# Finish phase, MLP pipeline: layer-1 group order, per-group layer-2 waits on the first activations, and layer 3 of the previous chunk spread between layer-2 groups

A Trainium2 kernel in raw Bass, reviewed for correctness before it was run.

## The reference

~~~python
import numpy as np
import jax
import jax.numpy as jnp
def _softmax(x, axis=-1):
    return jax.nn.softmax(x, axis=axis)
def _gelu(x):
    return jax.nn.gelu(x, approximate=True)
def _silu(x):
    return jax.nn.silu(x)
def _sigmoid(x):
    return jax.nn.sigmoid(x)
def _layernorm(x, axis=-1, eps=1e-05):
    m = jnp.mean(x, axis=axis, keepdims=True)
    v = jnp.var(x, axis=axis, keepdims=True)
    return (x - m) / jnp.sqrt(v + eps)
def _scatter_add(tgt, idx, src, axis=0):
    return tgt.at[idx].add(src)
def _segment_sum(src, seg, n):
    return jax.ops.segment_sum(src, seg, n)
kernel_name = 'mk_gnn_ffn_d1_gnn_r8_6ff0ff'
def setup_inputs(seed: int=0):
    np.random.seed(seed)
    _w = jnp.asarray
    def _rec_inputs():
        import jax
        import jax.numpy as jnp
        _gk = jax.random.key(seed)
        x = -0.0002117 + 1 * jax.random.normal(jax.random.fold_in(_gk, 1), (6250, 512), jnp.float32)
        src = jax.random.randint(jax.random.fold_in(_gk, 2), (100000,), 0, 6250, jnp.int32)
        dst = jnp.minimum((6250 * jax.random.uniform(jax.random.fold_in(_gk, 3), (100000,)) ** 2.0).astype(jnp.int32), 49999)
        _o = jnp.argsort(dst, stable=True)
        src = src[_o]
        dst = dst[_o]
        edge_attr_8 = jax.random.uniform(jax.random.fold_in(_gk, 12), (100000, 8), jnp.float32, 0.0, 1)
        return (x, src, dst, edge_attr_8)
    x, src, dst, edge_attr_8 = _rec_inputs()
    def _L0_gnn_setup():
        import jax, jax.numpy as jnp
        import numpy as np
        N = 6250
        E = 100000
        IN_DIM = 512
        OUT_DIM = 64
        NUM_HEADS = 8
        NEG_SLOPE = 0.2
        key = jax.random.key(seed)
        ks = jax.random.split(key, 8)
        feat = jax.random.normal(ks[0], (N, IN_DIM), dtype=jnp.float32)
        dist = jax.random.uniform(ks[1], (E, NUM_HEADS), dtype=jnp.float32)
        src = jax.random.randint(ks[2], (E,), 0, N, dtype=jnp.int32)
        dst = jax.random.randint(ks[3], (E,), 0, N, dtype=jnp.int32)
        W = jax.random.normal(ks[4], (NUM_HEADS * OUT_DIM, IN_DIM), dtype=jnp.float32) / np.sqrt(IN_DIM)
        b = jax.random.normal(ks[5], (NUM_HEADS * OUT_DIM,), dtype=jnp.float32) * 0.01
        w_att_src = jax.random.normal(ks[6], (NUM_HEADS, OUT_DIM), dtype=jnp.float32)
        w_att_dst = jax.random.normal(ks[7], (NUM_HEADS, OUT_DIM), dtype=jnp.float32)
        return {'feat': feat, 'dist': dist, 'src': src, 'dst': dst, 'W': W, 'b': b, 'w_att_src': w_att_src, 'w_att_dst': w_att_dst}
    _L0_gnn_all = _L0_gnn_setup()
    _L0_gnn_in = {k: v for k, v in _L0_gnn_all.items() if k in ('W', 'b', 'w_att_src', 'w_att_dst')}
    del _L0_gnn_all
    def _L0_ffn_setup():
        import jax, jax.numpy as jnp
        import numpy as np
        MARK_AX, OP_ADD, OP_SUB = (0, 1, 2)
        ALU_LO, ALU_HI = (16, 32)
        AX_CARRY_LO, AX_CARRY_HI = (48, 64)
        OPCODE_BASE = 80
        OUTPUT_LO, OUTPUT_HI, CARRY = (128, 144, 160)
        NIB_A, NIB_B, OP_START = (0, 1, 10)
        RESULT, CARRY_OUT = (100, 101)
        GE_POS, GE_DIM = (8, 160)
        OPC_ADD, OPC_SUB = (25, 26)
        B, S, D = (8, 512, 512)
        def _decode_nibble(x, base):
            return jnp.argmax(x[..., base:base + 16] > 0.5, axis=-1).astype(x.dtype)
        def _pipeline(h, W, b):
            for i in range(3):
                h = jnp.einsum('bspd,od->bspo', h, W[i]) + b[i]
                if i < 2:
                    h = jax.nn.relu(h)
            return h
        key = jax.random.key(seed)
        kx, k1, k2, k3, k4 = jax.random.split(key, 5)
        x_bd = jax.random.uniform(kx, (B, S, D), dtype=jnp.float32)
        Wa = jax.random.normal(k1, (3, GE_DIM, GE_DIM), dtype=jnp.float32) * 0.05
        ba = jax.random.normal(k2, (3, GE_DIM), dtype=jnp.float32) * 0.05
        Ws = jax.random.normal(k3, (3, GE_DIM, GE_DIM), dtype=jnp.float32) * 0.05
        bs = jax.random.normal(k4, (3, GE_DIM), dtype=jnp.float32) * 0.05
        return {'x_bd': x_bd, 'Wa': Wa, 'ba': ba, 'Ws': Ws, 'bs': bs}
    _L0_ffn_all = _L0_ffn_setup()
    _L0_ffn_in = {k: v for k, v in _L0_ffn_all.items() if k in ('Wa', 'ba', 'Ws', 'bs')}
    del _L0_ffn_all
    return {'x': x, 'src': src, 'dst': dst, 'edge_attr_8': edge_attr_8, 'L0_gnn_W': _L0_gnn_in['W'], 'L0_gnn_b': _L0_gnn_in['b'], 'L0_gnn_w_att_src': _L0_gnn_in['w_att_src'], 'L0_gnn_w_att_dst': _L0_gnn_in['w_att_dst'], 'L0_ffn_Wa': _L0_ffn_in['Wa'], 'L0_ffn_ba': _L0_ffn_in['ba'], 'L0_ffn_Ws': _L0_ffn_in['Ws'], 'L0_ffn_bs': _L0_ffn_in['bs']}
def reference(x, src, dst, edge_attr_8, L0_gnn_W, L0_gnn_b, L0_gnn_w_att_src, L0_gnn_w_att_dst, L0_ffn_Wa, L0_ffn_ba, L0_ffn_Ws, L0_ffn_bs):
    import jax
    import jax.numpy as jnp
    def _L0_gnn_ref(feat, dist, src, dst, W, b, w_att_src, w_att_dst):
        import jax, jax.numpy as jnp
        import numpy as np
        N = 6250
        E = 100000
        IN_DIM = 512
        OUT_DIM = 64
        NUM_HEADS = 8
        NEG_SLOPE = 0.2
        h = jax.nn.leaky_relu(feat @ W.T + b, negative_slope=NEG_SLOPE)
        h = h.reshape(N, NUM_HEADS, OUT_DIM)
        e_src = jnp.sum(h * w_att_src, axis=-1)
        e_dst = jnp.sum(h * w_att_dst, axis=-1)
        e = jax.nn.leaky_relu(e_src[src] + e_dst[dst], negative_slope=NEG_SLOPE)
        m = jax.ops.segment_max(e, dst, num_segments=N)
        ex = jnp.exp(e - m[dst])
        s = jax.ops.segment_sum(ex, dst, num_segments=N)
        a = ex / s[dst] * dist
        msg = h[src] * a[:, :, None]
        out = jax.ops.segment_sum(msg, dst, num_segments=N)
        return out.reshape(N, NUM_HEADS * OUT_DIM)
    def _L0_ffn_ref(x_bd, Wa, ba, Ws, bs):
        import jax, jax.numpy as jnp
        import numpy as np
        MARK_AX, OP_ADD, OP_SUB = (0, 1, 2)
        ALU_LO, ALU_HI = (16, 32)
        AX_CARRY_LO, AX_CARRY_HI = (48, 64)
        OPCODE_BASE = 80
        OUTPUT_LO, OUTPUT_HI, CARRY = (128, 144, 160)
        NIB_A, NIB_B, OP_START = (0, 1, 10)
        RESULT, CARRY_OUT = (100, 101)
        GE_POS, GE_DIM = (8, 160)
        OPC_ADD, OPC_SUB = (25, 26)
        B, S, D = (8, 512, 512)
        def _decode_nibble(x, base):
            return jnp.argmax(x[..., base:base + 16] > 0.5, axis=-1).astype(x.dtype)
        def _pipeline(h, W, b):
            for i in range(3):
                h = jnp.einsum('bspd,od->bspo', h, W[i]) + b[i]
                if i < 2:
                    h = jax.nn.relu(h)
            return h
        x = x_bd
        Bsz, seq, _ = x.shape
        x_ge = jnp.zeros((Bsz, seq, GE_POS, GE_DIM), dtype=x.dtype)
        x_ge = x_ge.at[..., 0, NIB_A].set(_decode_nibble(x, ALU_LO))
        x_ge = x_ge.at[..., 1, NIB_A].set(_decode_nibble(x, ALU_HI))
        x_ge = x_ge.at[..., 0, NIB_B].set(_decode_nibble(x, AX_CARRY_LO))
        x_ge = x_ge.at[..., 1, NIB_B].set(_decode_nibble(x, AX_CARRY_HI))
        x_ge = x_ge.at[..., :, OP_START + OPC_ADD].set(x[..., OPCODE_BASE + OPC_ADD][..., None])
        x_ge = x_ge.at[..., :, OP_START + OPC_SUB].set(x[..., OPCODE_BASE + OPC_SUB][..., None])
        mark = x[..., MARK_AX] > 0.5
        m_add = mark & (x[..., OP_ADD] > 0.5)
        m_sub = mark & ~(x[..., OP_ADD] > 0.5) & (x[..., OP_SUB] > 0.5)
        active = (m_add | m_sub).astype(x.dtype)
        y_add = _pipeline(x_ge, Wa, ba)
        y_sub = _pipeline(x_ge, Ws, bs)
        y = jnp.where(m_add[..., None, None], y_add, jnp.where(m_sub[..., None, None], y_sub, x_ge))
        res_lo = jnp.clip(jnp.round(y[..., 0, RESULT]), 0, 15).astype(jnp.int32)
        res_hi = jnp.clip(jnp.round(y[..., 1, RESULT]), 0, 15).astype(jnp.int32)
        oh_lo = jax.nn.one_hot(res_lo, 16, dtype=x.dtype) * active[..., None]
        oh_hi = jax.nn.one_hot(res_hi, 16, dtype=x.dtype) * active[..., None]
        carry = (jnp.round(y[..., 1, CARRY_OUT]) > 0.5).astype(x.dtype) * active
        out = x
        out = out.at[..., OUTPUT_LO:OUTPUT_LO + 16].add(2.0 * oh_lo)
        out = out.at[..., OUTPUT_HI:OUTPUT_HI + 16].add(2.0 * oh_hi)
        out = out.at[..., CARRY].add(carry)
        return out
    x = x + _L0_gnn_ref(_layernorm(x, axis=-1), edge_attr_8, src, dst, L0_gnn_W, L0_gnn_b, L0_gnn_w_att_src, L0_gnn_w_att_dst)
    x = x + _L0_ffn_ref(_layernorm(x, axis=-1)[None], L0_ffn_Wa, L0_ffn_ba, L0_ffn_Ws, L0_ffn_bs)[0]
    return x
_drawn_inputs = setup_inputs
def setup_inputs(seed=0):
    import zlib
    import numpy as np
    out = dict(_drawn_inputs(seed))
    spreads = {}
    factors = {'L0_gnn_b': 8.0}
    for name, (base, spread) in spreads.items():
        noise = np.random.default_rng([zlib.crc32(name.encode()), seed]).standard_normal(out[name].shape)
        drawn = base * np.exp(spread * noise) if base else spread * noise
        out[name] = jnp.asarray(drawn.astype(out[name].dtype))
    for name, factor in factors.items():
        out[name] = (out[name] * factor).astype(out[name].dtype)
    return out
~~~

## The kernel before

This version passed the check below.

Parts that the change does not touch are left out, as marked.

~~~python
from contextlib import ExitStack
import concourse.bass as bass
import numpy as np
from concourse import mybir
F32 = mybir.dt.float32
I32 = mybir.dt.int32
BF16 = mybir.dt.bfloat16
ALU = mybir.AluOpType
ACT = mybir.ActivationFunctionType
AX = mybir.AxisListType.X
P = 128
N, D, HEADS, E = 6250, 512, 8, 100000
HD = D // HEADS
SLOPE = 0.2
EPS = 1e-5
NODE_TILES = -(-N // P)
NODES = NODE_TILES * P
ROWS = NODES + P
NOWHERE = NODES
DC = D // P
ROW = D + HEADS
GROUP = 7
GROUPS = -(-E // (P * GROUP))
EDGE_TILES = GROUPS * GROUP
TINY = 1e-30
FAR = 1 << 20
LOWEST = -3e38
SAFE_WIDTH = 64.0
RMAX = bass.bass_isa.ReduceOp.max
GE = 160
REM = GE - P
RESULT, CARRY_OUT = 100, 101
NIB_A, NIB_B, OP_ADD_IN, OP_SUB_IN = 0, 1, 35, 36
X_OP_ADD, X_OP_SUB = 105, 106
OPS_AT = 16
PAIRS = OPS_AT + 18
COMBOS = [(0, 0), (0, 1), (1, 0), (1, 1)]
OUTS = 6
CHUNK = 4
CHUNKS = NODE_TILES // CHUNK
# ... lines 41 to 48 left out
def reused(turn, slots=2):
    return not (isinstance(turn, int) and turn < slots)
def dma_count(turn, slot, slots=2):
    if isinstance(turn, int):
# ... lines 53 to 72 left out
def project(nc, top, banks, t, keep):
    with ExitStack() as ctx:
        def sb(name, shape, dt=F32):
            return ctx.enter_context(nc.sbuf_tensor(name, shape, dt))
        def sem(name):
            return top.enter_context(nc.semaphore(name))
# ... lines 79 to 117 left out
        CONSTS = 6 * 16
        last = NODE_TILES - 1
        with nc.Block() as block:
# ... lines 121 to 220 left out
            def _(pe):
                def gemm(n, s):
# ... lines 223 to 226 left out
                    for c in range(DC):
                        mm = nc.tensor.matmul(ps_h[s][:, :], xnT[:, s, c * P:(c + 1) * P], wt[:, c, :],
                                              start=False, stop=(c == DC - 1))
                    mm.then_inc(s_h, 1)
                def transpose(n, s):
                    pe.wait_ge(s_xn, n + 1)
# ... lines 233 to 247 left out
            def _(act):
# ... lines 249 to 263 left out
                for n, s in turns(act, NODE_TILES):
# ... lines 265 to 267 left out
                    nc.scalar.activation(xnT[:, s, :], ps_t[s][:, :], ACT.Copy).then_inc(s_xnT, 1)
                    if not (isinstance(n, int) and n == last):
                        sqrt(n + 1, 1 - s)
                    if reused(n):
# ... lines 272 to 277 left out
def attend_any(nc, top, banks, t, keep, branch_semaphores):
    with ExitStack() as ctx:
        def sb(name, shape, dt=F32):
            return ctx.enter_context(nc.sbuf_tensor(name, shape, dt))
        def sem(name):
            branch_semaphores.append(top.enter_context(nc.semaphore(name)))
# ... lines 284 to 450 left out
def prepare(nc, top, banks, t, keep):
    with ExitStack() as ctx:
        def sb(name, shape, dt=F32):
            return ctx.enter_context(nc.sbuf_tensor(name, shape, dt))
        def sem(name):
            return top.enter_context(nc.semaphore(name))
# ... lines 457 to 479 left out
        with nc.Block() as block:
# ... lines 481 to 498 left out
            def _(dve):
# ... lines 500 to 513 left out
                nc.vector.tensor_reduce(spread[:, G2:G2 + HEADS], esrc, AX, ALU.max).then_inc(d["esrc_max"], 1)
                step(nc.vector.tensor_reduce(least[:, GROUPS:], esrc, AX, ALU.min))
                nc.vector.tensor_scalar_mul(spread[:, G2 + HEADS:], least[:, GROUPS:], -1.0
                                            ).then_inc(d["negated"], 1)
# ... lines 518 to 521 left out
                nc.vector.tensor_reduce(spread[:, 0:GROUPS], rel, AX, ALU.max).then_inc(d["rel_max"], 1)
                step(nc.vector.tensor_reduce(least[:, 0:GROUPS], rel, AX, ALU.min))
                nc.vector.tensor_scalar_mul(spread[:, GROUPS:G2], least[:, 0:GROUPS], -1.0
                                            ).then_inc(d["negated"], 1)
# ... lines 526 to 543 left out
                measures = (over[:, :], reach[:, 0:GROUPS], reach[:, GROUPS:G2], width[:, :])
                for i, measure in enumerate(measures):
                    nc.vector.tensor_reduce(excess[:, i:i + 1], measure, AX, ALU.max).then_inc(d["excess"], 1)
                dve.wait_ge(d["excess"], len(measures))
                for i, limit in enumerate((0.0, float(P - 1), 0.0, SAFE_WIDTH)):
                    nc.vector.tensor_scalar(keep["excess"][:, i:i + 1], excess[:, i:i + 1], limit, None, ALU.is_gt
                                            ).then_inc(d["far"], 1)
                dve.wait_ge(d["far"], len(measures))
                step(nc.vector.tensor_reduce(keep["general"][:, :], keep["excess"][:, :], AX, ALU.max))
def attend_windows(nc, top, banks, t, keep, branch_semaphores):
    with ExitStack() as ctx:
        def sb(name, shape, dt=F32):
            return ctx.enter_context(nc.sbuf_tensor(name, shape, dt))
        def sem(name):
            return branch_semaphores.pop() if branch_semaphores else top.enter_context(nc.semaphore(name))
# ... lines 559 to 603 left out
        def stage(u, slot, lag, do):
            if isinstance(u, int) and not 0 <= u - lag < GROUPS:
                return
            do(u - lag, (slot - lag) % S3)
        def old(g):
            return reused(g, S3)
        with nc.Block() as block:
            @block.sync
            def _(sp):
# ... lines 613 to 618 left out
                def store(g, s):
                    base = sp.value_load(keep["bases_int"][0:1, bass.ds(g, 1)], min_val=0, max_val=NODES)
                    if isinstance(g, int) and g == 0:
                        sp.wait_ge(d["evac"], 1)
                        sp.wait_ge(d["evac_w"], 1)
# ... lines 624 to 626 left out
                def load_carry(g, s):
                    if isinstance(g, int) and g == 0:
                        return
                    base = sp.value_load(keep["bases_int"][0:1, bass.ds(g, 1)], min_val=0, max_val=NODES)
# ... lines 631 to 653 left out
            def _(dve):
# ... lines 655 to 706 left out
                def carry_in(g, s):
                    if isinstance(g, int) and g == 0:
                        return
                    dve.wait_ge(d["evac"], g + 1)
# ... lines 711 to 724 left out
            def _(pe):
                def at_edges(g, s):
                    pe.wait_ge(d["memberT"], g + 1)
                    pe.wait_ge(s_win[s], filled(g, s, 48))
                    if not (isinstance(g, int) and g == 0):
                        pe.wait_ge(d["at_dst"], g)
                    for j in range(GROUP):
# ... lines 732 to 735 left out
                def transpose(g, s):
                    pe.wait_ge(d["member16"], g + 1)
                    if not (isinstance(g, int) and g == 0):
                        pe.wait_ge(d["memberT"], g)
                    for j in range(GROUP):
# ... lines 741 to 743 left out
                def add_up(g, s, part):
# ... lines 745 to 754 left out
                    if part == 1:
                        if not (isinstance(g, int) and g == 0):
                            pe.wait_ge(d["evac_w"], g)
                        pe.wait_ge(d["ex_lo"], g + 1)
# ... lines 759 to 764 left out
                for u, slot in rounds(pe, 2):
                    stage(u, slot, 1, at_edges)
                    stage(u, slot, 2, lambda g, s: add_up(g, s, 0))
                    stage(u, slot, 0, transpose)
                    stage(u, slot, 2, lambda g, s: add_up(g, s, 1))
            @block.scalar
            def _(act):
                def copy(out, in_):
                    return nc.scalar.activation(out, in_, ACT.Copy)
                def set_src(g, s):
                    if old(g):
                        act.wait_ge(s_g[s], filled(g - S3, s, 48 * GROUP))
                    copy(src_idx[:, s, :], keep["src"][:, bass.ds(g, 1), :].rearrange("p o j -> p (o j)")
                         ).then_inc(s_idx, 1)
                def exps(g, s):
                    act.wait_ge(d["diff"], g + 1)
                    if old(g):
                        act.wait_ge(d["sums"], g - 2)
                    nc.scalar.activation(ex[:, s, :, :], diff[:, s, :, :], ACT.Exp).then_inc(d["ex"], 1)
                    act.wait_ge(d["ex"], g + 1)
                    copy(ex3[:, s, :, 0, :], ex[:, s, :, :]).then_inc(d["ex_hi"], 1)
                def exps_middle(g, s):
                    act.wait_ge(d["ex_rest"], g + 1)
                    copy(ex3[:, s, :, 1, :], ex_rest[:, :, :]).then_inc(d["ex_mid"], 1)
                def widen_member(g, s):
                    act.wait_ge(d["member16"], g + 1)
                    if old(g):
                        act.wait_ge(d["sums"], g - 2)
                    copy(member[:, s, :, :], member16[:, s, :, :]).then_inc(d["member"], 1)
                def turn_member(g, s):
                    act.wait_ge(d["member_t"], g + 1)
                    if old(g):
                        act.wait_ge(d["edge_dst"], g - 2)
                    copy(memberT[:, s, :, :], member_t[:, 0:GROUP * P].rearrange("p (j c) -> p j c", j=GROUP)
                         ).then_inc(d["memberT"], 1)
                def evacuate(g, s):
                    act.wait_ge(d["sums"], g + 1)
                    if old(g):
                        act.wait_ge(s_put[s], filled(g - S3, s, 48))
                    copy(summed[:, s, 0:D], sums[s][:, :]).then_inc(d["evac"], 1)
                copy(ident16[:, :], keep["ident"][:, :]).then_inc(s_i16, 1)
                set_src(0, 0)
                for u, slot in rounds(act, 3):
                    stage(u, slot, -1, set_src)
                    stage(u, slot, 1, exps)
                    stage(u, slot, 0, widen_member)
                    stage(u, slot, 1, exps_middle)
                    stage(u, slot, 0, turn_member)
                    stage(u, slot, 3, evacuate)
def finish(nc, top, banks, t, keep):
    with ExitStack() as ctx:
        def sb(name, shape, dt=F32):
            return ctx.enter_context(nc.sbuf_tensor(name, shape, dt))
        def sem(name):
            return top.enter_context(nc.semaphore(name))
        C = CHUNK
        w1 = sb("w1", [PAIRS, 5, P])
        w1_part = [sb(f"w1_part{i}", [PAIRS, 5, P], BF16) for i in range(3)]
        w1_rest = sb("w1_rest", [PAIRS, 5, P])
        w1_sum = [sb(f"w1_sum{i}", [PAIRS, 5, P], BF16) for i in range(3)]
        w1_pick = sb("w1_pick", [PAIRS, 3])
        w2 = sb("w2", [P, 13, P])
        w3 = sb("w3", [P, 5, 8])
        b2 = sb("b2", [P, 5])
        b3 = sb("b3", [P, 8])
        countdown = sb("countdown", [P, 64])
        digits = sb("digits", [P, 2, 16])
        x = sb("x_in", [P, 2, C, D])
        agg = sb("agg_in", [P, 2, C, ROW])
        y = sb("y", [P, 2, C, D])
        res = sb("res", [P, 2, C, D])
        wsum = sb("wsum", [P, C, HEADS])
        rsum = sb("rsum", [P, C, HEADS])
        stats = sb("fstats", [P, C, 6])
        mean_var = sb("fmean_var", [P, C, 2])
        var_eps = sb("fvar_eps", [P, C])
        std = sb("fstd", [P, C])
        rstd = sb("frstd", [P, C])
        hits = sb("hits", [P, C, 64])
        best = sb("best", [P, C, 4])
        first = sb("first", [P, C, 4])
        feats = sb("feats", [P, 2, C, PAIRS], BF16)
        ops_rest = sb("ops_rest", [P, C, 2])
        ident16 = sb("fident16", [P, P], BF16)
        flags = sb("flags", [P, C, 3])
        both = sb("both", [P, 2, C, 2])
        picks = sb("picks", [P, 2, C, 2])
        active = sb("active", [P, 2, C])
        active2 = sb("active2", [P, 2, C])
        featsT = sb("featsT", [PAIRS, C * P], BF16)
        h1 = sb("h1", [P, 5, C * P])
        h2 = sb("h2", [P, 5, C * P])
        v3 = sb("v3", [P, C, 8])
        added = sb("added", [P, C, 3])
        subbed = sb("subbed", [P, C, 3])
        value = sb("value", [P, C, 3])
        clipped = sb("clipped", [P, C, 3])
        shifted = sb("shifted", [P, C, 3])
        rounded = sb("rounded", [P, C, 3])
        hot = sb("hot", [P, C, 2, 16])
        carry = sb("carry", [P, C])
        feats_t = banks[0][:, :].bitcast(BF16)
        layer = banks[1:7]
        y3 = banks[7]
        s_dve_on, s_sp_on, s_pe_on = sem("fin_dve_went_on"), sem("fin_sp_went_on"), sem("fin_pe_went_on")
        s_w = sem("mlp_weights_loaded")
        s_ones = sem("feats_ones_set")
        s_in = [sem("chunk_loaded0"), sem("chunk_loaded1")]
        s_out = [sem("out_stored0"), sem("out_stored1")]
        parts = {k: sem("w1_" + k) for k in ("hi", "rest", "mid", "lo")}
        s_w1, s_i16 = sem("w1_split"), sem("fin_ident16_set")
        per_chunk = ("wsum rsum x1 var_eps std rstd res best first ops_hi ops_rest ops_mid ops_rest2 ops_lo "
                     "feats_nibbles flags both m_add all "
                     "m_sub active active2 feats_t featsT mm h1 h2 y3 v3 added subbed value clipped shifted "
                     "rounded carry carried").split()
        per_tile = "scaled stats mean_var y hits hot placed".split()
        d = {k: sem("fin_" + k) for k in per_chunk + per_tile}
        def chunks(eng):
            for c in range(4):
                yield c, c % 2, C
            with eng.Fori(2, CHUNKS // 2) as i:
                yield 2 * i, 0, C
                yield 2 * i + 1, 1, C
            yield CHUNKS, 0, NODE_TILES - CHUNKS * C
        LAST = NODE_TILES - CHUNKS * C
        def is_last(c):
            return isinstance(c, int) and c == CHUNKS
        with nc.Block() as block:
            @block.sync
            def _(sp):
                for name, tile in (("w1", w1), ("w1_pick", w1_pick), ("w2", w2), ("w3", w3), ("b2", b2), ("b3", b3),
                                   ("countdown", countdown), ("digits", digits)):
                    whole = tile[:, :, :] if len(tile.shape) == 3 else tile[:, :]
                    sp.dma_start(whole, t[name]).then_inc(s_w, 16)
                def load(c, s, k):
                    if reused(c):
                        wait_alone(sp, d["res"], c - 1, s_sp_on)
                    rows = bass.ds(c * (C * P), k * P)
                    sp.dma_start(x[:, s, 0:k, :], t["x"][rows, :].rearrange("(k p) n -> p k n", p=P)
                                 ).then_inc(s_in[s], 16)
                    sp.dma_start(agg[:, s, 0:k, :], t["agg"][rows, :].rearrange("(k p) n -> p k n", p=P)
                                 ).then_inc(s_in[s], 16)
                def store(c, s, k):
                    wait_alone(sp, d["placed"], c * C + k, s_sp_on)
                    wait_alone(sp, d["carried"], c + 1, s_sp_on)
                    if k == C:
                        sp.dma_start(t["out"][bass.ds(c * (C * P), C * P), :].rearrange("(k p) n -> p k n", p=P),
                                     res[:, s, :, :]).then_inc(s_out[s], 16)
                    else:
                        rows = N - CHUNKS * C * P
                        sp.dma_start(t["out"][N - rows:N, :], res[0:rows, s, 0, :]).then_inc(s_out[s], 16)
                for c, s, k in chunks(sp):
                    load(c, s, k)
                    if reused(c, 3):
                        store(c - 3, 1 - s, C)
                store(CHUNKS - 2, 0, C)
                store(CHUNKS - 1, 1, C)
                store(CHUNKS, 0, NODE_TILES - CHUNKS * C)
                sp.wait_ge(s_out[0], dma_count(CHUNKS, 0))
                sp.wait_ge(s_out[1], dma_count(CHUNKS - 1, 1))
            @block.gpsimd
            def _(pool):
                for c, s, k in chunks(pool):
                    pool.wait_ge(d["y"], c * C + k)
                    if reused(c):
                        pool.wait_ge(s_out[s], dma_count(c - 2, s))
                    nc.gpsimd.tensor_tensor(res[:, s, 0:k, :], x[:, s, 0:k, :], y[:, s, 0:k, :], ALU.add
                                            ).then_inc(d["res"], 1)
            @block.scalar
            def _(act):
                def sqrt(c, k):
                    act.wait_ge(d["var_eps"], c + 1)
                    nc.scalar.activation(std[:, 0:k], var_eps[:, 0:k], ACT.Sqrt).then_inc(d["std"], 1)
                def features(c, k):
                    w = k * P
                    act.wait_ge(d["feats_t"], c + 1)
                    if reused(c, 1):
                        act.wait_ge(d["mm"], 10 * (c - 1) + 5)
                    nc.scalar.activation(featsT[:, 0:w], feats_t[0:PAIRS, 0:w], ACT.Copy).then_inc(d["featsT"], 1)
                def relu1(c, k):
                    w = k * P
                    for g in range(5):
                        act.wait_ge(d["mm"], 10 * c + g + 1)
                        nc.scalar.activation(h1[:, g, 0:w], layer[g][:, 0:w], ACT.Relu).then_inc(d["h1"], 1)
                def relu2(c, k, groups):
                    w = k * P
                    for g in groups:
                        act.wait_ge(d["mm"], 10 * c + 5 + g + 1)
                        if reused(c, 1):
                            act.wait_ge(d["y3"], c)
                        nc.scalar.activation(h2[:, g, 0:w], layer[(5 + g) % 6][:, 0:w], ACT.Relu,
                                             bias=b2[:, g:g + 1]).then_inc(d["h2"], 1)
                act.wait_ge(s_w, 8 * 16)
                nc.scalar.activation(ident16[:, :], keep["ident"][:, :], ACT.Copy).then_inc(s_i16, 1)
                sqrt(0, C)
                features(0, C)
                for c, s, k in chunks(act):
                    relu1(c, k)
                    if not is_last(c):
                        if isinstance(c, int) and c == CHUNKS - 1:
                            sqrt(c + 1, LAST)
                        else:
                            sqrt(c + 1, C)
                    relu2(c, k, (0, 1, 2))
                    if not is_last(c):
                        features(c + 1, LAST if isinstance(c, int) and c == CHUNKS - 1 else C)
                    relu2(c, k, (3, 4))
            @block.tensor
            def _(pe):
                def transpose(c, s, k):
                    for name in ("ops_hi", "ops_mid", "ops_lo"):
                        pe.wait_ge(d[name], c + 1)
                    if reused(c, 1):
                        pe.wait_ge(d["featsT"], c)
                    wait_alone(pe, d["feats_nibbles"], c + 1, s_pe_on)
                    for j in range(k):
                        last = nc.tensor.transpose(feats_t[0:PAIRS, j * P:(j + 1) * P], feats[:, s, j, :],
                                                   ident16[:, :])
                    last.then_inc(d["feats_t"], 1)
                def layer1(c, k):
                    w = k * P
                    pe.wait_ge(d["featsT"], c + 1)
                    for g in range(5):
                        if reused(c, 1):
                            pe.wait_ge(d["h2"], 5 * (c - 1) + min(g + 2, 5))
                        nc.tensor.matmul(layer[g][:, 0:w], w1_sum[2][:, g, :], featsT[:, 0:w], start=True,
                                         stop=True).then_inc(d["mm"], 1)
                def layer2(c, k, groups):
                    w = k * P
                    for g in groups:
                        bank = layer[(5 + g) % 6]
                        if g < 4:
                            pairs = ((g, g), (4 + g, 4))
                        else:
                            pairs = tuple((8 + i, i) for i in range(5))
                        for i, (weights, units) in enumerate(pairs):
                            last = nc.tensor.matmul(bank[:, 0:w], w2[:, weights, :], h1[:, units, 0:w],
                                                    start=(i == 0), stop=(i == len(pairs) - 1))
                        last.then_inc(d["mm"], 1)
                def layer3(c, k):
                    pe.wait_ge(d["h2"], 5 * (c + 1))
                    if reused(c, 1):
                        pe.wait_ge(d["v3"], c)
                    for j in range(k):
                        for g in range(5):
                            last = nc.tensor.matmul(y3[:, 8 * j:8 * j + 8], h2[:, g, j * P:(j + 1) * P],
                                                    w3[:, g, :], start=(g == 0), stop=(g == 4))
                    last.then_inc(d["y3"], 1)
                pe.wait_ge(s_w, 8 * 16)
                pe.wait_ge(s_ones, 2)
                pe.wait_ge(s_i16, 1)
                pe.wait_ge(s_w1, 3)
                transpose(0, 0, C)
                for c, s, k in chunks(pe):
                    layer1(c, k)
                    if reused(c, 1):
                        layer3(c - 1, C)
                    pe.wait_ge(d["h1"], 5 * (c + 1))
                    layer2(c, k, (0, 1, 2))
                    if not is_last(c):
                        transpose(c + 1, 1 - s, LAST if isinstance(c, int) and c == CHUNKS - 1 else C)
                    layer2(c, k, (3, 4))
                layer3(CHUNKS, LAST)
            @block.vector
            def _(dve):
                def front(c, s, k):
                    def need(name):
                        dve.wait_ge(d[name], c + 1)
                    def need_tiles(name):
                        dve.wait_ge(d[name], c * C + k)
                    loaded = 2 * dma_count(c, s) if isinstance(c, int) else (c - s) * 16 + 32
                    dve.wait_ge(s_in[s], loaded)
                    xk, ak = x[:, s, 0:k, :], agg[:, s, 0:k, :]
                    nc.vector.tensor_scalar_max(wsum[:, 0:k, :], ak[:, :, D:ROW], TINY).then_inc(d["wsum"], 1)
                    need("wsum")
                    nc.vector.reciprocal(rsum[:, 0:k, :], wsum[:, 0:k, :]).then_inc(d["rsum"], 1)
                    need("rsum")
                    for j in range(k):
                        heads = agg[:, s, j, 0:D].rearrange("p (h d) -> p h d", h=HEADS)
                        nc.vector.tensor_tensor(heads, heads, rsum[:, j, :].unsqueeze(2)
                                                .to_broadcast([P, HEADS, HD]), ALU.mult).then_inc(d["scaled"], 1)
                    need_tiles("scaled")
                    nc.vector.tensor_tensor(xk, xk, ak[:, :, 0:D], ALU.add).then_inc(d["x1"], 1)
                    need("x1")
                    for j in range(k):
                        nc.vector.bn_stats(stats[:, j, :], x[:, s, j, :]).then_inc(d["stats"], 1)
                    wait_alone(dve, d["stats"], c * C + k, s_dve_on)
                    for j in range(k):
                        nc.vector.bn_aggr(mean_var[:, j, :], stats[:, j, :]).then_inc(d["mean_var"], 1)
                    need_tiles("mean_var")
                    nc.vector.tensor_scalar_add(var_eps[:, 0:k], mean_var[:, 0:k, 1], EPS).then_inc(d["var_eps"], 1)
                    need("std")
                    nc.vector.reciprocal(rstd[:, 0:k], std[:, 0:k]).then_inc(d["rstd"], 1)
                    need("rstd")
                    if reused(c):
                        dve.wait_ge(d["res"], c - 1)
                    for j in range(k):
                        nc.vector.tensor_scalar(y[:, s, j, :], x[:, s, j, :], mean_var[:, j, 0:1], rstd[:, j:j + 1],
                                                ALU.subtract, ALU.mult).then_inc(d["y"], 1)
                    need_tiles("y")
                    if reused(c):
                        dve.wait_ge(d["feats_t"], c - 1)
                    def ops(part):
                        return feats[:, s, 0:k, OPS_AT:].rearrange("p k (i w o) -> p k i w o", i=3, w=3)[:, :, part]
                    def spread(in_):
                        return in_.unsqueeze(2).to_broadcast([P, k, 3, 2])
                    codes = y[:, s, 0:k, X_OP_ADD:X_OP_SUB + 1]
                    nc.vector.tensor_copy(ops(0), spread(codes)).then_inc(d["ops_hi"], 1)
                    need("ops_hi")
                    nc.vector.tensor_tensor(ops_rest[:, 0:k, :], codes, ops(0)[:, :, 0, :], ALU.subtract
                                            ).then_inc(d["ops_rest"], 1)
                    need("ops_rest")
                    nc.vector.tensor_copy(ops(1), spread(ops_rest[:, 0:k, :])).then_inc(d["ops_mid"], 1)
                    need("ops_mid")
                    nc.vector.tensor_tensor(ops_rest[:, 0:k, :], ops_rest[:, 0:k, :], ops(1)[:, :, 0, :],
                                            ALU.subtract).then_inc(d["ops_rest2"], 1)
                    need("ops_rest2")
                    nc.vector.tensor_copy(ops(2), spread(ops_rest[:, 0:k, :])).then_inc(d["ops_lo"], 1)
                    for j in range(k):
                        nc.vector.scalar_tensor_tensor(hits[:, j, :], y[:, s, j, 16:80], 0.5, countdown[:, :],
                                                       ALU.is_gt, ALU.mult).then_inc(d["hits"], 1)
                    nc.vector.tensor_scalar(flags[:, 0:k, :], y[:, s, 0:k, 0:3], 0.5, None, ALU.is_gt
                                            ).then_inc(d["flags"], 1)
                    need_tiles("hits")
                    nc.vector.tensor_reduce(best[:, 0:k, :], hits[:, 0:k, :].rearrange("p k (f j) -> p k f j", j=16),
                                            AX, ALU.max).then_inc(d["best"], 1)
                    need("best")
                    nc.vector.tensor_scalar(first[:, 0:k, :], best[:, 0:k, :], -1.0, 16.0, ALU.mult, ALU.add
                                            ).then_inc(d["first"], 1)
                    need("first")
                    for j in range(k):
                        ins = nc.vector.scalar_tensor_tensor(
                            feats[:, s, j, 0:12].rearrange("p (w f) -> p w f", w=3),
                            best[:, j, :].unsqueeze(1).to_broadcast([P, 3, 4]), 0.0,
                            first[:, j, :].unsqueeze(1).to_broadcast([P, 3, 4]), ALU.is_gt, ALU.mult)
                    ins.then_inc(d["feats_nibbles"], 1)
                def choose(c, s, k):
                    def need(name):
                        dve.wait_ge(d[name], c + 1)
                    need("flags")
                    mark, add, sub = (flags[:, 0:k, i] for i in range(3))
                    nc.vector.tensor_tensor(picks[:, s, 0:k, 0], mark, add, ALU.mult).then_inc(d["m_add"], 1)
                    nc.vector.tensor_tensor(both[:, s, 0:k, 0], mark, sub, ALU.mult).then_inc(d["both"], 1)
                    need("both")
                    nc.vector.tensor_tensor(both[:, s, 0:k, 1], both[:, s, 0:k, 0], add, ALU.mult
                                            ).then_inc(d["all"], 1)
                    need("all")
                    nc.vector.tensor_tensor(picks[:, s, 0:k, 1], both[:, s, 0:k, 0], both[:, s, 0:k, 1],
                                            ALU.subtract).then_inc(d["m_sub"], 1)
                    need("m_sub")
                    need("m_add")
                    nc.vector.tensor_tensor(active[:, s, 0:k], picks[:, s, 0:k, 0], picks[:, s, 0:k, 1], ALU.add
                                            ).then_inc(d["active"], 1)
                    need("active")
                    nc.vector.tensor_scalar_mul(active2[:, s, 0:k], active[:, s, 0:k], 2.0).then_inc(d["active2"], 1)
                def tail(c, s, k):
                    def need(name):
                        dve.wait_ge(d[name], c + 1)
                    need("y3")
                    nc.vector.tensor_tensor(v3[:, 0:k, :], y3[:, 0:8 * k].rearrange("p (k o) -> p k o", o=8),
                                            b3[:, :].unsqueeze(1).to_broadcast([P, k, 8]), ALU.add
                                            ).then_inc(d["v3"], 1)
                    need("v3")
                    nc.vector.tensor_tensor(added[:, 0:k, :], v3[:, 0:k, 0:3],
                                            picks[:, s, 0:k, 0:1].to_broadcast([P, k, 3]), ALU.mult
                                            ).then_inc(d["added"], 1)
                    nc.vector.tensor_tensor(subbed[:, 0:k, :], v3[:, 0:k, 3:6],
                                            picks[:, s, 0:k, 1:2].to_broadcast([P, k, 3]), ALU.mult
                                            ).then_inc(d["subbed"], 1)
                    need("added")
                    need("subbed")
                    nc.vector.tensor_tensor(value[:, 0:k, :], added[:, 0:k, :], subbed[:, 0:k, :], ALU.add
                                            ).then_inc(d["value"], 1)
                    need("value")
                    nc.vector.tensor_scalar(clipped[:, 0:k, :], value[:, 0:k, :], 0.0, 15.0, ALU.max, ALU.min
                                            ).then_inc(d["clipped"], 1)
                    need("clipped")
                    nc.vector.tensor_scalar_add(shifted[:, 0:k, :], clipped[:, 0:k, :], ROUNDER
                                                ).then_inc(d["shifted"], 1)
                    need("shifted")
                    nc.vector.tensor_scalar_add(rounded[:, 0:k, :], shifted[:, 0:k, :], -ROUNDER
                                                ).then_inc(d["rounded"], 1)
                    need("rounded")
                    need("res")
                    for j in range(k):
                        nc.vector.tensor_tensor(hot[:, j, :, :], digits[:, :, :],
                                                rounded[:, j, 0:2].unsqueeze(2).to_broadcast([P, 2, 16]),
                                                ALU.is_equal).then_inc(d["hot"], 1)
# ... lines 1153 to 1177 left out
                for c, s, k in chunks(dve):
                    if not is_last(c):
                        after = LAST if isinstance(c, int) and c == CHUNKS - 1 else C
                        front(c + 1, 1 - s, after)
                    if reused(c, 1):
                        tail(c - 1, 1 - s, C)
                    if not is_last(c):
                        choose(c + 1, 1 - s, after)
                tail(CHUNKS, 0, LAST)
ROUNDER = 1.5 * 2.0 ** 23
SHAPES = {
# ... lines 1189 to 1193 left out
def program(nc, t):
    with ExitStack() as top:
        def sb(name, shape, dt=F32):
            return top.enter_context(nc.sbuf_tensor("k_" + name, shape, dt))
        keep = {
# ... lines 1199 to 1206 left out
            "ident": top.enter_context(nc.sbuf_tensor("ident", [P, P], F32)),
            "esrc": top.enter_context(nc.sbuf_tensor("esrc", [P, NODE_TILES * HEADS], F32)),
            "edst": top.enter_context(nc.sbuf_tensor("edst", [P, NODE_TILES * HEADS], F32)),
        }
        banks = [top.enter_context(nc.psum_tensor(f"bank{i}", [P, 512], F32)) for i in range(8)]
        t["h"] = nc.dram_tensor("table_h", (ROWS, ROW), F32).ap()
        t["agg"] = nc.dram_tensor("table_agg", (ROWS, ROW), F32).ap()
        t["maxima"] = nc.dram_tensor("table_maxima", (ROWS, 2 * HEADS), F32).ap()
        t["shifts"] = nc.dram_tensor("table_shifts", (ROWS, 6 * HEADS), BF16).ap()
# ... lines 1216 to 1224 left out
def layout(x, src, dst, edge_attr_8, L0_gnn_W, L0_gnn_b, L0_gnn_w_att_src, L0_gnn_w_att_dst,
# ... lines 1226 to 1250 left out
    nets = [(L0_ffn_Wa, L0_ffn_ba), (L0_ffn_Ws, L0_ffn_bs)]
    for g, (net, pos) in enumerate(COMBOS):
        w, b = nets[net]
        last = slice(REM * g, REM * (g + 1))
# ... lines 1255 to 1275 left out
    a["countdown"] = np.broadcast_to(np.tile(16.0 - np.arange(16), 4).astype(np.float32), (P, 64))
    a["digits"] = np.broadcast_to(np.arange(16).astype(np.float32), (P, 2, 16))
    return a
def kernel(**inputs):
# ... lines 1280 to 1285 left out
    for name, shape in SHAPES.items():
        assert arrays["in_" + name].shape == shape, name
        dt = mybir.dt.from_np(arrays["in_" + name].dtype)
        t[name] = nc.dram_tensor("in_" + name, shape, dt, kind="ExternalInput").ap()
    t["out"] = nc.dram_tensor("out", (N, D), F32, kind="ExternalOutput").ap()
# ... lines 1291 to 1293 left out
~~~

## The change

The change keeps TensorE busier in the MLP of the last phase. Layer 1 and its ReLU now handle the shared group 4 first, so each of layer-2 groups 0 to 2 can start once group 4 and its own group are activated, without waiting for all five. Layer 3 of the previous chunk is cut into tiles (0, 1), (2,) and (3,) and placed between layer-2 groups, to fill the time TensorE would spend waiting for ReLUs. The wait on `h2` for layer-1 group 4 is dropped because no layer-2 output uses its bank.

~~~diff
--- before.py
+++ after.py
@@ -886,8 +886,9 @@
                 yield 2 * i, 0, C
                 yield 2 * i + 1, 1, C
             yield CHUNKS, 0, NODE_TILES - CHUNKS * C
         LAST = NODE_TILES - CHUNKS * C
+        ORDER1 = (4, 0, 1, 2, 3)
         def is_last(c):
             return isinstance(c, int) and c == CHUNKS
         with nc.Block() as block:
             @block.sync
@@ -942,10 +943,10 @@
                         act.wait_ge(d["mm"], 10 * (c - 1) + 5)
                     nc.scalar.activation(featsT[:, 0:w], feats_t[0:PAIRS, 0:w], ACT.Copy).then_inc(d["featsT"], 1)
                 def relu1(c, k):
                     w = k * P
-                    for g in range(5):
-                        act.wait_ge(d["mm"], 10 * c + g + 1)
+                    for i, g in enumerate(ORDER1):
+                        act.wait_ge(d["mm"], 10 * c + i + 1)
                         nc.scalar.activation(h1[:, g, 0:w], layer[g][:, 0:w], ACT.Relu).then_inc(d["h1"], 1)
                 def relu2(c, k, groups):
                     w = k * P
                     for g in groups:
@@ -983,16 +984,17 @@
                     last.then_inc(d["feats_t"], 1)
                 def layer1(c, k):
                     w = k * P
                     pe.wait_ge(d["featsT"], c + 1)
-                    for g in range(5):
-                        if reused(c, 1):
-                            pe.wait_ge(d["h2"], 5 * (c - 1) + min(g + 2, 5))
+                    for g in ORDER1:
+                        if reused(c, 1) and g < 4:
+                            pe.wait_ge(d["h2"], 5 * (c - 1) + g + 2)
                         nc.tensor.matmul(layer[g][:, 0:w], w1_sum[2][:, g, :], featsT[:, 0:w], start=True,
                                          stop=True).then_inc(d["mm"], 1)
                 def layer2(c, k, groups):
                     w = k * P
                     for g in groups:
+                        pe.wait_ge(d["h1"], 5 * c + min(g + 2, 5))
                         bank = layer[(5 + g) % 6]
                         if g < 4:
                             pairs = ((g, g), (4 + g, 4))
                         else:
@@ -1000,32 +1002,39 @@
                         for i, (weights, units) in enumerate(pairs):
                             last = nc.tensor.matmul(bank[:, 0:w], w2[:, weights, :], h1[:, units, 0:w],
                                                     start=(i == 0), stop=(i == len(pairs) - 1))
                         last.then_inc(d["mm"], 1)
-                def layer3(c, k):
-                    pe.wait_ge(d["h2"], 5 * (c + 1))
-                    if reused(c, 1):
-                        pe.wait_ge(d["v3"], c)
-                    for j in range(k):
+                def layer3(c, k, tiles):
+                    if tiles[0] == 0:
+                        pe.wait_ge(d["h2"], 5 * (c + 1))
+                        if reused(c, 1):
+                            pe.wait_ge(d["v3"], c)
+                    for j in tiles:
                         for g in range(5):
                             last = nc.tensor.matmul(y3[:, 8 * j:8 * j + 8], h2[:, g, j * P:(j + 1) * P],
                                                     w3[:, g, :], start=(g == 0), stop=(g == 4))
-                    last.then_inc(d["y3"], 1)
+                    if tiles[-1] == k - 1:
+                        last.then_inc(d["y3"], 1)
                 pe.wait_ge(s_w, 8 * 16)
                 pe.wait_ge(s_ones, 2)
                 pe.wait_ge(s_i16, 1)
                 pe.wait_ge(s_w1, 3)
                 transpose(0, 0, C)
                 for c, s, k in chunks(pe):
                     layer1(c, k)
                     if reused(c, 1):
-                        layer3(c - 1, C)
-                    pe.wait_ge(d["h1"], 5 * (c + 1))
-                    layer2(c, k, (0, 1, 2))
+                        layer3(c - 1, C, (0, 1))
+                    layer2(c, k, (0,))
+                    if reused(c, 1):
+                        layer3(c - 1, C, (2,))
+                    layer2(c, k, (1,))
+                    if reused(c, 1):
+                        layer3(c - 1, C, (3,))
+                    layer2(c, k, (2,))
                     if not is_last(c):
                         transpose(c + 1, 1 - s, LAST if isinstance(c, int) and c == CHUNKS - 1 else C)
                     layer2(c, k, (3, 4))
-                layer3(CHUNKS, LAST)
+                layer3(CHUNKS, LAST, range(LAST))
             @block.vector
             def _(dve):
                 def front(c, s, k):
                     def need(name):
~~~

## The check

The check is the build for the chip, then a run in the instruction-level simulator with its race detector on. The run must end, and the outputs must be finite and agree with the reference within bounds. The ways it can end:

A. it passes
B. a data race: two accesses to the same memory (SBUF, PSUM or DRAM) that nothing orders, a PSUM bank conflict among them
C. a semaphore race: a wait that different increments can meet, or an increment or clear that is not ordered with a wait and can change what the wait sees
D. deadlock or hang: instructions wait on each other for ever, whether the build finds the cycle, the simulator stops, or the run times out
E. NaN or inf turns up in an output or on the way
F. wrong values: finite, but they differ from the reference by more than the check allows
G. a read of memory that was never written or still holds another tile's data, or an access out of bounds
H. the build refuses the kernel: no space, an operand or instruction that the hardware rules do not allow, or a check of the builder such as low-precision accumulation
I. the chip stops the program with an error

## The review, before the run

Only the ScalarE and TensorE streams of `finish` change. Operands, weights and sums are the same; only order and waits differ.

**Order of `mm` against `relu1`.** `layer1` and `relu1` both iterate `ORDER1 = (4, 0, 1, 2, 3)`. The i-th matmul raises `mm` to 10c+i+1, and `act.wait_ge(d["mm"], 10 * c + i + 1)` uses the position, not the group. Group 0, for example, is second on both sides, at 10c+2. Layer 3 does not touch `mm`, so there are still ten increments per chunk. The thresholds in `relu2` (10c+5+g+1) and `features` (10(c-1)+5) keep their meaning.

**`h1` counts against `layer2`.** After `relu1`, count 5c+1 means group 4, 5c+2 group 0, 5c+3 group 1, 5c+4 group 2 and 5c+5 group 3. Layer-2 group g<4 reads `h1` groups g and 4 and waits for 5c+g+2, exactly the count at which both are present. Group 4 reads all five and waits for 5c+5 through `min(g + 2, 5)`.

**PSUM banks written by layer 2.** Its output goes to `layer[(5 + g) % 6]`, which is banks 5, 0, 1, 2, 3 of `layer`.
- Groups 1 to 4 overwrite layer-1 banks 0 to 3, whose `relu1` readers finish at 5c+2, 5c+3, 5c+4 and 5c+5.
- The waits there are 5c+3, 5c+4, 5c+5 and 5c+5, so each read is finished.
- Bank 5 was last read by `relu2(c-1)` group 0, at `h2` 5(c-1)+1. Layer-1 group 0 has already waited for 5(c-1)+2.

**PSUM banks written by layer 1.** Banks 0 to 3 were last read by `relu2(c-1)` groups 1 to 4, that is `h2` 5(c-1)+g+2, which is the new wait.

**The dropped wait.** Bank 4 is the place that deserves the least trust. Only layer-1 group 4 writes it, and its last reader is `relu1(c-1)` group 4, at `h1` 5(c-1)+1. TensorE passed 5(c-1)+5 in `layer2(c-1, k, (3, 4))`, earlier in its own stream. The write is ordered without any `h2` wait.

**`h1` reuse.** `relu1(c)` first overwrites `h1[:, 4]` after `mm` 10c+1. All layer-2 readers of chunk c-1 have finished by 10c, and `relu2(c-1)` already made ScalarE wait for that.

**Split layer 3.** The waits `h2 >= 5c` and `v3 >= c-1` for `layer3(c-1)` stand before tiles (0, 1), so they cover tiles 2 and 3.
- `y3` rises once, on tile 3, because `tiles[-1] == k - 1` holds only for `(3,)`. In the last call LAST = 49-48 = 1, and `range(1)` satisfies both tests.
- `relu2(c)` waits for `y3 >= c` before it overwrites `h2`, and VectorE's `tail` waits for the same semaphore before it reads the bank.
- Each eight-column accumulation group closes before the next begins. `start=True` clears written-bits but not data, so finished columns in bank 7 survive, as before.

**Deadlock.** `y3` now rises after layer-2 group 1, and `relu2(c)` waits for it. On the way TensorE needs at most `h1` 5c+3, which `relu1(c)` delivers before any `relu2(c)`. The later `transpose(c+1)` needs `front(c+1)`, which needs `sqrt(c+1)`; ScalarE issues that right after `relu1(c)`. `v3 >= c-1` comes from `tail(c-2)`, which VectorE reaches after `front(c)`. There is no cycle.

**Loop edges.** Chunks 0 to 3 are unrolled, 4 to 11 run in `Fori(2, 6)`, and 12 stands alone. Chunk 0 skips the `h2` waits and layer 3. The symbolic waits have the same form as existing ones. Group indices, tile tuples and `k` are Python values, so no branch depends on a register.

**Checked and safe.** `featsT` reuse still waits for all five layer-1 matmuls. Shapes, dtypes and initialisation are unchanged. No semaphore gains a second incrementing engine. A few more register expressions on TensorE are a small build risk.

Chances: A 93%, B 2%, C 1%, D 2%, E 0.3%, F 0.7%, G 0.3%, H 0.5%, I 0.2%.

Forecast: A

## The result

The version passed the check.

## Which parts matter

Each of these was run through the same check:

- the change without its part at lines 946 to 947 (from `for g in range(5):`) of the kernel before: failed with a data race ("PsumBankConflict: PSUM bank conflict (core 0): Activation READ(bank1) and the earlier PE WRITE(bank1) both use PSUM bank 1, partitions 0-31, and nothing orders them: the earlier instruction is PE instruction #3583 and engine Activation is only synchronized with PE instructions through #3582. Two engines may not access one 2048-byte PSUM bank within the same 32-partition quadrant at the same time, reads included and whether or not their bytes overlap (here partitions 0-127 on PE and 0-127 on Activation): the bank is one single-ported RAM per partition and")
- the change without its part at lines 987 to 995 (from `for g in range(5):`) of the kernel before: read memory that it had not written, or went out of bounds ("RuntimeError: Attempt to read data for psum tensor bank5 (id: 6) accessed memory that's uninitialized")

## Why

The version passes. The riskiest places hold for these reasons.

**`mm` pairing between TensorE and ScalarE.** `mm` is one counter, so a count says how many layer-1 matmuls and layer-2 groups have finished, not which group. After the change both `layer1` and `relu1` walk `ORDER1 = (4, 0, 1, 2, 3)`, and `relu1` waits by position: `act.wait_ge(d["mm"], 10 * c + i + 1)`. The i-th ReLU therefore reads the bank that the i-th matmul wrote. Two runs show that this pairing is necessary.

- With `relu1` left in natural order, the check reports a race on bank 1 between "Activation READ(bank1)" and "PE WRITE(bank1)". `layer = banks[1:7]`, so `layer[0]` is bank 1. The ReLU of group 0 then waits for 10c+1, which the group 4 matmul meets, while group 0's own matmul is the next one. The message fits: ScalarE is synchronised only through #3582 and the write is #3583.
- With the part at lines 987 to 995 left out, `layer1` is back in natural order while `relu1` starts with group 4. That ReLU then waits for a count that group 0's matmul meets, and reads `layer[4]`, which is bank 5. The run stops on "bank5 (id: 6) accessed memory that's uninitialized". In the printed code of this phase only `relu1` group 4 reads that bank, because layer 2 uses `layer[(5 + g) % 6]`, which is never index 4.

The second run also removed the new wait in `layer2`. It therefore does not test that wait alone; its message points to the order.

**Layer-2 start.** `pe.wait_ge(d["h1"], 5 * c + min(g + 2, 5))` counts group 4 first. At 5c+2 groups 4 and 0 are present, at 5c+3 group 1, and so on. Group g<4 reads `h1` groups g and 4. Group 4 reads all five and waits for 5c+5. The same count frees the bank, since layer-2 group g for g≥1 overwrites `layer[g - 1]`, whose ReLU ended at 5c+g+1. For groups 1 to 3 a wait one lower would free the bank but leave `h1` group g unordered (not run).

**The dropped `h2` wait.** Inside `layer1`, group 4 now has only the `featsT` wait in front of it. Its bank was last read by ReLU group 4 of the previous chunk, at `h1` 5(c-1)+1. TensorE already passed 5(c-1)+5 in `layer2(c, k, (3, 4))` of that previous trip. Groups 0 to 3 keep `5 * (c - 1) + g + 2`, the count at which `relu2` has read their banks. No run puts the dropped wait to a separate test; it rests on the pass and on this count.

**Split layer 3.** The `h2` and `v3` waits stand before tiles (0, 1), and the later tiles follow in the same stream. `if tiles[-1] == k - 1:` raises `y3` once per chunk, so `act.wait_ge(d["y3"], c)` in `relu2` and `need("y3")` in `tail` keep their meaning. Raising it on every piece would let both through early (not run). Each tile's five matmuls close their group before TensorE starts other work, so no partial sum is open in bank 7 between pieces. The last chunk has LAST = 1, and `range(1)` meets both tests.

**Progress.** TensorE needs at most `h1` 5c+3 before it raises `y3`, and ScalarE finishes `relu1(c)` before it reaches the `y3` wait in `relu2(c)`.

The evidence does not settle whether the split of layer 3 or the finer layer-2 waits save time, nor how either fails alone.

## On a chip

The pass shows ordering and values in the simulator, and no chip run or timing is shown. The Trainium skill's PSUM page says the hardware neither arbitrates nor stalls when two engines meet in one bank and quadrant, but raises an error, and that a colliding read mostly returns wrong data, so the `mm` pairing matters there as well. Whether TensorE actually idles less rests on nothing shown.

## The review in hindsight

The forecast was right. The deciding step was "uses the position, not the group", which matched the i-th matmul with the i-th ReLU. Both runs with a part left out fail exactly when that match is lost, in `bank1` and in `bank5`.

The review gave the least trust to the dropped wait on layer-1 group 4 and closed it with the earlier `h1` wait in TensorE's own stream. The pass agrees, though no run isolates that place.

One small blemish is the naming. The review counts the banks of layers 1 and 2 as indices of `layer`, so its "Bank 4" is the tool's `bank5` and its "Bank 5" is `bank6`. The opening of its paragraph on the banks of layer 2 says so, but a reader comparing it with a tool message has to shift by one.

## What to carry to other kernels

When a change reorders work that is signalled by one counting semaphore, list which item each count stands for on both engines, and make the waiter count by position in the same order. Reordering only the producer or only the consumer can let the wait pass for the wrong bank: here the reordered producer alone gave a PSUM bank race, and the reordered consumer, with the new `layer2` wait also left out, an uninitialised PSUM read. When a wait is dropped, find the last reads and writes of that bank by other engines and check that a wait earlier in the same stream already covers each of them.
